# A change to a kernel

A Trainium2 kernel in raw Bass. Each change is traced through the code before it is run; then its result is given, and at the end why.

## The kernel

This version passes the check below. Parts that the changes do not touch are left out, as marked.

~~~python
import concourse.bass as bass
from concourse import mybir
from contextlib import ExitStack
F32 = mybir.dt.float32
F16 = mybir.dt.float16
I32 = mybir.dt.int32
ALU = mybir.AluOpType
ACT = mybir.ActivationFunctionType
AX = mybir.AxisListType.X
P = 128
D0 = 16
HID = 64
D = 128
TW = D0 + 2
WIDE = 56
SLOTS = 8
ET = 8
LN_EPS = 1e-5
FAR = 1 << 20
class Steps:
    def __init__(self, eng, sem):
        self.eng, self.sem, self.base, self.n, self.per = eng, sem, 0, 0, 0
# ... lines 23 to 29 left out
    def link(self, ins):
        ins.then_inc(self.sem, 1)
        self.n += 1
        self.eng.wait_ge(self.sem, self.base + self.n)
def spread(ap, n):
    return ap.unsqueeze(len(ap.shape)).to_broadcast([*ap.shape, n])
def along(ap, n):
    return ap.unsqueeze(1).to_broadcast([ap.shape[0], n, ap.shape[1]])
# ... lines 38 to 42 left out
def live_turns(eng, body, more_sb, n):
    more = eng.value_load(more_sb[0:1, 0:1], min_val=0, max_val=n - 1)
    body(0)
    if n > 1:
        with eng.Fori(1, n) as i:
            with eng.If(i <= more):
                body(i)
            eng.nop()
    return more
# ... lines 52 to 57 stand in the diff
        unit = 2 * WIDE
        self.S = -(-N // (P * unit)) * unit
        self.NP = P * self.S
        self.PAD = self.NP - 1
# ... lines 62 to 70 stand in the diff
        sb = lambda n, s, d: ctx.enter_context(nc.sbuf_tensor(n, s, d))
        sem = lambda n: ctx.enter_context(nc.semaphore(n))
        ends = sb("a_ends", [P, 2, L], I32)
        endf = sb("a_endf", [P, 2, L], F32)
        quo = sb("a_quo", [P, 2, L], F32)
        quo_i = sb("a_quo_i", [P, 2, L], I32)
# ... lines 77 to 82 left out
        base = sb("a_base", [P, 4], F32)
# ... lines 84 to 93 left out
        zero = sb("a_zero", [P, S * D0 // 4], F32)
# ... lines 95 to 97 left out
        ends_ready = sem("a_ends_ready"); ends_padded = sem("a_ends_padded"); zero_ready = sem("a_zero_ready")
        step = sem("a_step"); totals = sem("a_totals"); bases = sem("a_bases")
# ... lines 100 to 106 left out
        attr_ready = sem("a_attr_ready"); stored = sem("a_stored"); zeroed = sem("a_zeroed")
# ... lines 108 to 115 left out
        def _(sp):
            sp.wait_ge(ends_padded, 1)
            for a, v in enumerate((src, dst)):
                sp.dma_start(ends[0:full, a, :], v[0:full * L].rearrange("(p c) -> p c", c=L)).then_inc(ends_ready, 16)
                sp.dma_start(ends[full:full + 1, a, 0:rest], v[full * L:z.E].rearrange("(p c) -> p c", p=1)).then_inc(ends_ready, 16)
            sp.wait_ge(fill_ready, 1)
            sp.dma_start(T["edges"].rearrange("(p c) w -> p (c w)", p=P), fill[:, :]).then_inc(filled, 16)
            sp.wait_ge(zero_ready, 1)
            for name in ("acc_s", "acc_d"):
# ... lines 125 to 132 stand in the diff
            sp.wait_ge(items_ready, 1)
            def body(i):
                for h in range(2):
                    if not isinstance(i, int):
                        sp.wait_ge(hot_ready, i * (2 * ET) + (h - 1) * ET)
                    c = (2 * i + h) * ET
                    sp.dma_start(keyb[h][:, :, :], keys[:, bass.ds(c, ET), :]).then_inc(keyb_ready[h], 16)
                    if not isinstance(i, int):
                        sp.wait_ge(packed[h], i * (16 * ET))
                    sp.dma_start(itemb[h][:, :, :], item[:, bass.ds(c, ET), :]).then_inc(itemb_ready[h], 16)
# ... lines 143 to 152 left out
            sp.wait_ge(zeroed, 16 * 13)
        @block.gpsimd
        def _(pool):
            pool.memset(ends[:, :, :], z.PAD).then_inc(ends_padded, 1)
            pool.memset(fill[:, :], z.PAD).then_inc(fill_ready, 1)
            def scatter(h, n):
                pool.wait_ge(filled, 16)
                wait_apart(pool, itemb_ready[h], n, K["passed"])
                for j in range(ET):
                    pool.indirect_dma_start(
                        T["edges"][:, :], bass.IndirectOffsetOnAxis(ap=itemb[h][:, j, 0:1], axis=0),
                        itemb[h][:, j, 1:3], None, bounds_check=z.CAP - 1, oob_is_err=False,
                    ).then_inc(packed[h], 16)
            def body(i):
                for h in range(2):
                    scatter(h, 16 * (i + 1))
# ... lines 169 to 178 left out
        def _(dve):
            v = nc.vector
            st = Steps(dve, step)
            v.memset(zero[:, :], 0.0).then_inc(zero_ready, 1)
            v.memset(onesL[:, :], 1.0)
            st.link(v.memset(zero16[:, :], 0.0))
            dve.wait_ge(ends_ready, 64)
# ... lines 186 to 212 left out
            st.link(v.tensor_scalar(K["more"][:, :], count_i[:, 0:1], both.bit_length() - 1, None, ALU.logical_shift_right))
            v.tensor_copy(count_i[:, 1:2], K["more"][:, :]).then_inc(items_ready, 1)
            def hot(h, n, first):
                dve.wait_ge(keyb_ready[h], n)
                for j in range(ET):
                    q = j % 2
                    if not (first and h == 0 and j < 2):
                        dve.wait_ge(hot_used, hot.base + ET * h + j - 1)
                    v.tensor_scalar(hot_slot[q][:, 0, :], K["iota"][:, 0:S], keyb[h][:, j, 0:1], None, ALU.is_equal)
                    v.tensor_scalar(hot_slot[q][:, 1, :], K["iota"][:, 0:S], keyb[h][:, j, 1:2], None, ALU.is_equal)
                    v.tensor_scalar(hot_part[q][:, 0, :], K["iota"][:, 0:P], keyb[h][:, j, 2:3], None, ALU.is_equal)
                    v.tensor_scalar(hot_part[q][:, 1, :], K["iota"][:, 0:P], keyb[h][:, j, 3:4], None, ALU.is_equal)
                    last = v.tensor_scalar(hot_part[q][:, 2, :], K["iota"][:, 0:P], keyb[h][:, j, 3:4], keyb[h][:, j, 4:5], ALU.is_equal, ALU.mult)
                    last.then_inc(hot_ready, 1)
            def body(i):
                hot.base = i * (2 * ET)
                for h in range(2):
                    hot(h, 16 * (i + 1), isinstance(i, int))
# ... lines 231 to 241 left out
            v.tensor_scalar(root[:, 1, :], hist[:, 1, :], 1.0, None, ALU.add).then_inc(deg_ready, 1)
# ... lines 243 to 248 left out
            v.tensor_tensor(attr[:, :, 2:4].rearrange("p s a -> p a s"), hist[:, 0:2, :], root[:, :, :], ALU.mult).then_inc(attr_ready, 1)
        @block.tensor
        def _(pe):
# ... lines 252 to 254 left out
            t.matmul(psb[:, 1:2], K["ones"][:, :], count_f[:, 1:2], start=True, stop=True).then_inc(bases, 1)
            for j in range(6):
                t.matmul(ps[j][:, 0:half], zero16[:, :], K["iota"][:, 0:half], start=True, stop=False)
            def add(n, j):
# ... lines 259 to 265 left out
            def body(i):
                for j in range(2 * ET):
                    add(i * (2 * ET) + j + 1, j)
            turns(pe, body, TURN)
            if NB % 2:
                for j in range(ET):
                    add(TURN * 2 * ET + j + 1, j)
            for j in range(6):
                last = t.matmul(ps[j][:, 0:half], zero16[:, :], K["iota"][:, 0:half], start=False, stop=True)
            last.then_inc(hist_done, 1)
# ... lines 276 to 285 stand in the diff
        @block.gpsimd
# ... lines 287 to 293 stand in the diff
            for name in ("w_ref", "w_ref_out", "w_self_a", "w_self_b", "w_enc0"):
                last = v.memset(K[name][...], 0.0)
            last.then_inc(cleared, 1)
            v.memset(K["ones"][:, :], 1.0)
            v.memset(K["eps"][:, :], LN_EPS)
            dve.wait_ge(patterns, 1)
            v.tensor_copy(K["iota"][:, :], wide[:, :])
            v.tensor_copy(K["trash"][:, :], chan[:, :])
            v.tensor_scalar(K["ident"][:, :], diff[:, :], 0.0, None, ALU.is_equal)
            v.tensor_scalar(K["earlier"][:, :], diff[:, :], 0.0, None, ALU.is_lt)
            v.tensor_scalar(K["before"][:, :], diff[:, :], 0.0, None, ALU.is_gt).then_inc(made, 1)
        @block.sync
        def _(sp):
# ... lines 307 to 320 left out
            for j in range(SLOTS):
                rows = slice(D0 * j, D0 * (j + 1))
# ... lines 323 to 341 left out
def normalise(v, st, act_turn, x, sums, centred, square, out, width, n):
# ... lines 343 to 345 left out
    st.link(v.tensor_tensor(square, centred, centred, ALU.mult))
    v.tensor_reduce(sums[:, 2, :], square, AX, ALU.add).then_inc(act_turn[0], 1)
    st.eng.wait_ge(act_turn[1], n)
    st.link(v.reciprocal(sums[:, 3, :], sums[:, 3, :]))
    st.link(v.tensor_tensor(square, centred, spread(sums[:, 3, :], width), ALU.mult))
    return v.tensor_scalar(out, square, 0.0, None, ALU.max)
def phase_rows(nc, K, z, T):
# ... lines 353 to 359 stand in the diff
        centred = sb("b_centred", [P, W, D0], F32)
        square = sb("b_square", [P, W, D0], F32)
        sums = sb("b_sums", [P, 4, W], F32)
        loaded = [sem(f"b_loaded{h}") for h in range(2)]
        stored = [sem(f"b_stored{h}") for h in range(2)]
        step = sem("b_step"); ready = sem("b_ready"); var_ready = sem("b_var"); root_ready = sem("b_root")
# ... lines 366 to 370 left out
            def body(i):
                for h in range(2):
                    if not isinstance(i, int):
                        sp.wait_ge(ready, 2 * i + (h - 1))
                    sp.dma_start(xb[h][:, :, :], slots(T["x"], 2 * i + h)).then_inc(loaded[h], 16)
                    sp.dma_start(ab[h][:, :, :], slots(T["attr"], 2 * i + h)).then_inc(loaded[h], 16)
            turns(sp, body, TURN)
        @block.vector
        def _(dve):
            v = nc.vector
            st = Steps(dve, step)
            def body(i):
                st.begin(i)
                for h in range(2):
                    dve.wait_ge(loaded[h], 32 * i + 32)
                    if not isinstance(i, int):
                        dve.wait_ge(stored[h], 16 * i)
                    v.tensor_copy(row[h][:, :, D0:TW], ab[h][:, :, 0:2])
                    normalise(v, st, (var_ready, root_ready), xb[h][:, :, :], sums, centred[:, :, :],
                              square[:, :, :], row[h][:, :, 0:D0], D0, 2 * i + h + 1).then_inc(ready, 1)
            turns(dve, body, TURN)
        @block.scalar
        def _(act):
            def body(i):
                for h in range(2):
                    act.wait_ge(var_ready, 2 * i + h + 1)
                    nc.scalar.activation(sums[:, 3, :], sums[:, 2, :], ACT.Sqrt, bias=K["eps"][:, 0:1],
                                         scale=1.0 / D0).then_inc(root_ready, 1)
                    act.wait_ge(ready, 2 * i + h + 1)
                    act.dma_start(slots(T["rows"], 2 * i + h), row[h][:, :, :]).then_inc(stored[h], 16)
# ... lines 401 to 403 left out
def phase_reflect_edges(nc, K, z, T):
    B = ET * P
    with ExitStack() as ctx:
        sb = lambda n, s, d: ctx.enter_context(nc.sbuf_tensor(n, s, d))
        sem = lambda n: ctx.enter_context(nc.semaphore(n))
        ends = [sb(f"r_ends{h}", [P, ET, 2], I32) for h in range(2)]
        row = [sb(f"r_row{h}", [P, ET, 2, TW], F32) for h in range(2)]
        rowT = sb("r_rowT", [2 * TW, ET, P], F32)
# ... lines 412 to 421 stand in the diff
        msg = sb("r_msg", [P, ET, 2, D0], F32)
        inv = sb("r_inv", [P, ET, 2], F32)
        dot = sb("r_dot", [P, ET, 2], F32)
        coef = sb("r_coef", [P, ET], F32)
        total = [sb(f"r_total{h}", [P, 2, ET, D0], F32) for h in range(2)]
# ... lines 427 to 429 left out
        psR = ctx.enter_context(nc.psum_tensor("r_psR", [P, ET, P], F32))
        psS = ctx.enter_context(nc.psum_tensor("r_psS", [P, 2, ET, D0], F32))
        ends_ready = [sem(f"r_ends_ready{h}") for h in range(2)]
# ... lines 433 to 439 stand in the diff
        block = ctx.enter_context(nc.Block())
        rows_of = lambda t, k: t[bass.ds(k * B, B), :].rearrange("(p j) w -> p j w", j=ET)
        @block.sync
        def _(sp):
# ... lines 444 to 479 stand in the diff
            def body(i):
                for h in range(2):
                    k = 2 * i + h
                    pe.wait_ge(endf_ready, k + 1)
                    for a in range(2):
                        if not (isinstance(i, int) and h == 0 and a == 0):
                            pe.wait_ge(numbers_used, 2 * k + a)
                        for j in range(ET):
                            last = t.matmul(psR[:, j, :], endf[:, j, a:a + 1].to_broadcast([P, P]), K["ident"][:, :], start=True, stop=True)
                        last.then_inc(row_numbers, 1)
                    wait_apart(pe, rows_ready[h], (i + 1) * (32 * ET), K["passed"])
# ... lines 491 to 500 left out
                        last = t.matmul(psV[:, j, :], hid[:, j, :], K["w_ref_out"][:, :], start=True, stop=True)
                    last.then_inc(vec_ps, 1)
# ... lines 503 to 509 stand in the diff
        def _(act):
            def body(i):
                for h in range(2):
                    k = 2 * i + h
                    act.wait_ge(rowT_ps, k + 1)
                    nc.scalar.activation(rowT[:, :, :], psT[:, :, :], ACT.Copy).then_inc(rowT_ready, 1)
                    act.wait_ge(hid_ps, k + 1)
                    nc.scalar.activation(hid[:, :, :], psH[:, :, :], ACT.Relu, bias=K["b_ref"][:, 0:1]).then_inc(hid_ready, 1)
                    act.wait_ge(totals_ready, k + 1)
                    act.dma_start(rows_of(T["plan"], k), plan[h][:, :, :]).then_inc(planned[h], 16)
            more = live_turns(act, body, K["more"], z.PAIRS)
            for h in range(2):
                wait_apart(act, planned[h], more * 16 + 16, K["passed"])
        @block.vector
        def _(dve):
            v = nc.vector
            st = Steps(dve, step)
            def body(i):
                st.begin(i)
                for h in range(2):
                    k = 2 * i + h
                    dve.wait_ge(ends_ready[h], 16 * (i + 1))
                    if not isinstance(i, int):
                        dve.wait_ge(planned[h], 16 * i)
                        dve.wait_ge(added_to[0], i * (32 * ET) + (h - 1) * (16 * ET))
                        dve.wait_ge(added_to[1], i * (32 * ET) + (h - 1) * (16 * ET))
                    v.tensor_copy(endf[:, :, :], ends[h][:, :, :]).then_inc(endf_ready, 1)
# ... lines 537 to 558 stand in the diff
                    st.link(v.tensor_tensor(prod[:, :, :, :], vec[:, :, :, :], vec[:, :, :, :], ALU.mult))
                    st.link(v.tensor_reduce(inv[:, :, :], prod[:, :, :, :], AX, ALU.add))
                    st.link(v.tensor_scalar(inv[:, :, :], inv[:, :, :], 1e-24, None, ALU.max))
                    st.link(v.reciprocal(inv[:, :, :], inv[:, :, :]))
                    st.link(v.tensor_tensor(prod[:, :, :, :], vec[:, :, :, :], x, ALU.mult))
                    st.link(v.tensor_reduce(dot[:, :, :], prod[:, :, :, :], AX, ALU.add))
                    st.link(v.scalar_tensor_tensor(dot[:, :, :], dot[:, :, :], 2.0, inv[:, :, :], ALU.mult, ALU.mult))
# ... lines 566 to 573 left out
                    st.link(v.tensor_tensor(swap[:, :, :, :], swap[:, :, :, :], prod[:, :, :, :], ALU.subtract))
                    both = spread(coef[:, :], 2 * D0).rearrange("p j (a f) -> p j a f", a=2)
                    v.tensor_tensor(msg[:, :, :, :], swap[:, :, :, :], both, ALU.mult).then_inc(msg_ready, 1)
                    dve.wait_ge(sum_ps, k + 1)
                    v.tensor_copy(total[h][:, :, :, :], psS[:, :, :, :]).then_inc(totals_ready, 1)
            live_turns(dve, body, K["more"], z.PAIRS)
def phase_reflect_nodes(nc, K, z, T):
# ... lines 581 to 587 stand in the diff
        acc = [sb(f"n_acc{h}", [P, 2, W, D0], F32) for h in range(2)]
        feat = [sb(f"n_feat{h}", [P, W, D0], F32) for h in range(2)]
        hb = [sb(f"n_h{h}", [P, W, D0], F32) for h in range(2)]
# ... lines 591 to 604 left out
        step = sem("n_step"); ready = sem("n_ready"); var_ready = sem("n_var"); root_ready = sem("n_root")
# ... lines 606 to 611 left out
        def _(sp):
            def body(i):
                for h in range(2):
                    k = 2 * i + h
                    if not isinstance(i, int):
                        wait_apart(sp, stored[h], 32 * i, K["passed"])
                        wait_apart(sp, ready, 2 * i + (h - 1), K["passed"])
                    for to, name in ((row[h][:, :, :], "rows"), (xb[h][:, :, :], "x"), (ab[h][:, :, :], "attr"),
                                     (acc[h][:, 0, :, :], "acc_s"), (acc[h][:, 1, :, :], "acc_d")):
                        sp.dma_start(to, slots(T[name], k)).then_inc(loaded[h], 16)
# ... lines 622 to 652 left out
        def _(act):
            def body(i):
                for h in range(2):
# ... lines 656 to 665 left out
                    nc.scalar.activation(sums[:, 3, :], sums[:, 2, :], ACT.Sqrt, bias=K["eps"][:, 0:1], scale=1.0 / D0).then_inc(root_ready, 1)
# ... lines 667 to 673 left out
        def _(pool):
            def body(i):
                for h in range(2):
                    k = 2 * i + h
                    if not isinstance(i, int):
                        wait_apart(pool, hT_ps, 2 * i + (h - 1), K["passed"])
                    wait_apart(pool, loaded[h], 80 * (i + 1), K["passed"])
                    pool.tensor_copy(feat[h][:, :, :], row[h][:, :, 0:D0]).then_inc(packed, 1)
            turns(pool, body, TURN)
        @block.vector
        def _(dve):
# ... lines 685 to 687 left out
            def body(i):
                st.begin(i)
                for h in range(2):
# ... lines 691 to 697 left out
                    v.tensor_tensor(vec[:, :, :], psV[:, 0:W, :], along(bias, W), ALU.add).then_inc(vec_used, 1)
# ... lines 699 to 712 left out
                    for a in range(2):
                        st.link(v.tensor_tensor(y[:, :, :], y[:, :, :], acc[h][:, a, :, :], ALU.add))
                    st.link(v.scalar_tensor_tensor(xb[h][:, :, :], y[:, :, :], 0.0, xb[h][:, :, :], ALU.max, ALU.add))
                    normalise(v, st, (var_ready, root_ready), xb[h][:, :, :], sums, y[:, :, :], prod[:, :, :],
                              hb[h][:, :, :], D0, k + 1).then_inc(ready, 1)
            turns(dve, body, TURN)
def phase_encode(nc, K, z, T):
# ... lines 720 to 726 stand in the diff
        hid = [sb(f"e_hid{h}", [P, W, P], F32) for h in range(2)]
        feat = [sb(f"e_feat{h}", [P, W, D], F32) for h in range(2)]
        acc = [sb(f"e_acc{h}", [P, W, D], F32) for h in range(2)]
        psT = ctx.enter_context(nc.psum_tensor("e_psT", [P, P], F32))
        psH = ctx.enter_context(nc.psum_tensor("e_psH", [P, W, P], F32))
        psX = [ctx.enter_context(nc.psum_tensor(f"e_psX{h}", [P, W, D], F32)) for h in range(2)]
# ... lines 733 to 741 left out
            def body(i):
                for h in range(2):
                    if not isinstance(i, int):
                        sp.wait_ge(acc_ready, 2 * i + (h - 1))
                    sp.dma_start(hb[h][:, :, :], slots(T["h"], 2 * i + h)).then_inc(loaded[h], 16)
                    sp.dma_start(ab[h][:, :, :], slots(T["attr"], 2 * i + h)).then_inc(loaded[h], 16)
            turns(sp, body, TURN)
        @block.tensor
        def _(pe):
            t = nc.tensor
            def body(i):
                for h in range(2):
                    k = 2 * i + h
                    pe.wait_ge(loaded[h], 32 * (i + 1))
                    t.transpose(psT[:, :], hb[h][:, :, :].rearrange("p s f -> p (s f)"), K["ident"][:, :]).then_inc(hT_ps, 1)
# ... lines 757 to 768 left out
        def _(act):
            def body(i):
                for h in range(2):
                    k = 2 * i + h
                    act.wait_ge(hT_ps, k + 1)
                    nc.scalar.activation(hT[h][:, :], psT[:, :], ACT.Copy).then_inc(hT_ready, 1)
                    act.wait_ge(hid_ps, k + 1)
                    nc.scalar.activation(hid[h][:, :, :], psH[:, :, :], ACT.Relu, bias=K["b_enc0"][:, 0:1]).then_inc(hid_ready, 1)
                    act.wait_ge(acc_ready, k + 1)
                    act.dma_start(slots(T["feat"], k), feat[h][:, :, :]).then_inc(stored[h], 16)
                    act.dma_start(slots(T["acc"], k), acc[h][:, :, :]).then_inc(stored[h], 16)
# ... lines 780 to 783 left out
        def _(dve):
            v = nc.vector
            def body(i):
                for h in range(2):
                    k = 2 * i + h
                    dve.wait_ge(feat_ps, k + 1)
                    if not isinstance(i, int):
                        dve.wait_ge(stored[h], 32 * i)
                    v.tensor_tensor(feat[h][:, :, :], psX[h][:, :, :], along(K["b_enc1"][:, :], W), ALU.add).then_inc(feat_ready, 1)
                    dve.wait_ge(feat_ready, k + 1)
                    dve.wait_ge(loaded[h], 32 * (i + 1))
                    v.tensor_tensor(acc[h][:, :, :], feat[h][:, :, :], spread(ab[h][:, :, 3], D), ALU.mult).then_inc(acc_ready, 1)
            turns(dve, body, TURN)
def phase_spread(nc, K, z, T, layer):
    B = ET * P
    c = f"s{layer}_"
# ... lines 800 to 811 stand in the diff
        totals_ready = sem("totals_ready"); added = sem("added"); step = sem("step")
        block = ctx.enter_context(nc.Block())
# ... lines 814 to 850 stand in the diff
            def body(i):
                for h in range(2):
                    k = 2 * i + h
                    pe.wait_ge(plan_ready[h], 16 * (i + 1))
# ... lines 855 to 868 stand in the diff
        def _(dve):
            v = nc.vector
            def body(i):
                for h in range(2):
                    k = 2 * i + h
                    dve.wait_ge(numbers, k + 1)
# ... lines 875 to 881 stand in the diff
        def _(act):
            def body(i):
                for h in range(2):
                    k = 2 * i + h
                    if not isinstance(i, int):
                        act.wait_ge(added, i * (32 * ET) + (h - 1) * (16 * ET))
                    act.wait_ge(sum_ps, k + 1)
                    nc.scalar.activation(total[h][:, :, :], psS[:, :, :], ACT.Copy).then_inc(totals_ready, 1)
            live_turns(act, body, K["more"], z.PAIRS)
def phase_convolve(nc, K, z, T, layer, decode):
    S, W = z.S, SLOTS
# ... lines 893 to 899 stand in the diff
        ab = [sb(f"attr{h}", [P, W, 4], F32) for h in range(2)]
        new = [sb(f"new{h}", [P, W, D], F32) for h in range(2)]
        nacc = [sb(f"nacc{h}", [P, W, D], F32) for h in range(2)]
        accT = sb("accT", [P, W, P], F32)
        summed = sb("summed", [P, W, D], F32)
        norm = sb("norm", [P, W, D], F32)
# ... lines 906 to 910 left out
        step = sem("step"); accT_ps = sem("accT_ps"); accT_ready = sem("accT_ready"); prod_ps = sem("prod_ps")
# ... lines 912 to 926 left out
        def _(sp):
            def body(i):
                for h in range(2):
                    k = 2 * i + h
                    if not isinstance(i, int):
                        sp.wait_ge(ready, 2 * i + (h - 1))
                    sp.dma_start(acc[h][:, :, :], slots(T["acc"], k)).then_inc(loaded[h], 16)
                    sp.dma_start(feat[h][:, :, :], slots(T["feat"], k)).then_inc(loaded[h], 16)
                    sp.dma_start(ab[h][:, :, :], slots(T["attr"], k)).then_inc(loaded[h], 16)
                    if decode:
                        sp.dma_start(xb[h][:, :, :], slots(T["x"], k)).then_inc(loaded[h], 16)
# ... lines 938 to 970 left out
        def _(act):
            def body(i):
                for h in range(2):
# ... lines 974 to 977 left out
                    nc.scalar.activation(mean[:, 4, :], mean[:, 3, :], ACT.Sqrt, bias=K["eps"][:, 0:1]).then_inc(root_ready, 1)
# ... lines 979 to 986 left out
                    else:
                        act.dma_start(slots(T["feat"], k), new[h][:, :, :]).then_inc(stored[h], 16)
                        act.dma_start(slots(T["acc"], k), nacc[h][:, :, :]).then_inc(stored[h], 16)
# ... lines 990 to 993 left out
        def _(dve):
            v = nc.vector
            st = Steps(dve, step)
            def body(i):
                st.begin(i)
                for h in range(2):
# ... lines 1000 to 1005 left out
                    v.tensor_tensor(summed[:, :, :], summed[:, :, :], psY[:, :, :], ALU.add).then_inc(prod_used, 1)
# ... lines 1007 to 1016 left out
                    v.scalar_tensor_tensor(mean[:, 3, :], mean[:, 2, :], 1.0 / D, mean[:, 1, :], ALU.mult, ALU.add).then_inc(var_ready, 1)
# ... lines 1018 to 1024 left out
                    if not decode:
                        st.link(last)
                        v.tensor_tensor(nacc[h][:, :, :], new[h][:, :, :], spread(ab[h][:, :, 3], D), ALU.mult).then_inc(ready, 1)
                    else:
# ... lines 1029 to 1031 left out
                        v.tensor_tensor(ob[h][:, :, :], ob[h][:, :, :], psO[:, :, :], ALU.add).then_inc(ready, 1)
            turns(dve, body, TURN)
def phase_out(nc, z, T, out):
    with nc.semaphore("o_written") as written, nc.Block() as block:
# ... lines 1036 to 1039 left out
def gnn_kernel(nc, x, src, dst, w, out, stop=99):
    z = Shapes(x.shape[0], src.shape[0])
    T = {}
    for name, rows, width, dt in (
# ... lines 1044 to 1059 stand in the diff
            ("w_self_a", [P, SLOTS // 2, P], F32), ("w_self_b", [P, SLOTS // 2, P], F32),
            ("w_enc0", [P, SLOTS, D], F32), ("b_enc0", [P, 1], F32),
            ("w_enc1", [D, D], F32), ("b_enc1", [P, D], F32),
            ("w_conv", [D, D], F32), ("b_conv", [P, D], F32), ("ln_g", [P, D], F32), ("ln_b", [P, D], F32),
            ("w_dec0", [D, D], F32), ("b_dec0", [P, 1], F32), ("w_dec1", [D, D0], F32), ("b_dec1", [P, D0], F32),
        )}
        K["passed"] = ctx.enter_context(nc.semaphore("passed"))
# ... lines 1067 to 1102 left out
~~~

## The check

Each version is built for the chip and then run in the instruction-level simulator with its race detector on. The run must end, and the outputs must be finite and agree with the reference within bounds. A version can fail by a data race, a semaphore race, a deadlock, NaN or inf, wrong values, a read of memory that it has not written, or a refusal by the build. The simulator fills memory that was never written with NaN and refuses most reads of bytes that still belong to an earlier tile. The race detector takes semaphore waits and drains, with what follows from them, as order. Queue order serves between TensorE's matmuls and transposes, except in the row-tile case below; on another engine it does not order a compute instruction's write after an earlier compute instruction's read, whatever the distance. It also counts as data races, when nothing orders them, two engines on one PSUM bank and 32-partition quadrant, reads included; two matmuls from different row tiles of one tiling mode into one bank and quadrant; and two Pool instructions in which different Q7 cores both read or both write the same 16 partitions, the cores being counted from each operand's start partition. A wait on an engine's compute instruction covers its earlier compute instructions. Most reads of SBUF or PSUM bytes last written under another tensor's name are refused, padding included.

## Change 1, to the kernel above

~~~diff
--- before.py
+++ after.py
@@ -52,6 +52,16 @@
 def wait_apart(eng, sem, value, passed):
     eng.wait_ge(sem, value)
     eng.sem_inc(passed, 1)
+def cleared_after(nc, ctx, prefix=""):
+    made = []
+    def clear():
+        nc.clear_and_free_semaphores(made)
+        nc.all_engine_barrier()
+    ctx.callback(clear)
+    def sem(name):
+        made.append(nc.alloc_semaphore(prefix + name))
+        return made[-1]
+    return sem
 class Shapes:
     def __init__(self, N, E):
         self.N, self.E = N, E
@@ -62,9 +72,9 @@
         self.TRASH = self.NP
         self.L = -(-E // (P * ET)) * ET
         self.PAIRS = -(-E // (2 * ET * P))
-        self.CAP = self.PAIRS * 2 * ET * P
+        self.CAP = (self.PAIRS + 1) * 2 * ET * P
         assert N < self.NP and self.S % (2 * SLOTS) == 0 and self.S // 2 <= 512
-        assert self.NP + P < FAR and self.CAP < FAR
+        assert self.NP + 2 * P < FAR and self.CAP < FAR
 def phase_edges(nc, K, z, src, dst, T, x):
     S, L, half = z.S, z.L, z.S // 2
     with ExitStack() as ctx:
@@ -125,8 +135,8 @@
                 for q in range(4):
                     w = S * D0 // 4
                     sp.dma_start(T[name][0:z.NP, :].rearrange("(p s) f -> p (s f)", s=S)[:, q * w:(q + 1) * w], zero[:, :]).then_inc(zeroed, 16)
-                sp.dma_start(T[name][z.NP:z.NP + P, :], zero[:, 0:D0]).then_inc(zeroed, 16)
-            sp.dma_start(T["acc"][z.NP:z.NP + P, :], zero[:, 0:D]).then_inc(zeroed, 16)
+                sp.dma_start(T[name][z.NP:z.NP + 2 * P, :].rearrange("(p a) f -> p (a f)", a=2), zero[:, 0:2 * D0]).then_inc(zeroed, 16)
+            sp.dma_start(T["acc"][z.NP:z.NP + 2 * P, :].rearrange("(p a) f -> p (a f)", a=2), zero[:, 0:2 * D]).then_inc(zeroed, 16)
             sp.dma_start(T["x"][0:z.N, :], x[:, :]).then_inc(zeroed, 16)
             left = z.NP - z.N
             sp.dma_start(T["x"][z.N:z.NP, :].rearrange("(p c) f -> p (c f)", c=D0), zero[0:left // D0, 0:D0 * D0]).then_inc(zeroed, 16)
@@ -276,10 +286,10 @@
 def phase_constants(nc, K, z, w):
     with ExitStack() as ctx:
         sb = lambda n, s, d: ctx.enter_context(nc.sbuf_tensor(n, s, d))
-        sem = lambda n: ctx.enter_context(nc.semaphore(n))
+        sem = cleared_after(nc, ctx)
         wide = sb("c_wide", [P, max(z.S, P)], I32)
         diff = sb("c_diff", [P, P], I32)
-        chan = sb("c_chan", [P, 1], I32)
+        chan = sb("c_chan", [P, ET], I32)
         patterns = sem("c_patterns"); cleared = sem("c_cleared"); loaded = sem("c_loaded")
         made = sem("c_made")
         block = ctx.enter_context(nc.Block())
@@ -287,7 +297,7 @@
         def _(pool):
             pool.iota(wide[:, :], [[1, max(z.S, P)]], base=0, channel_multiplier=0)
             pool.iota(diff[:, :], [[1, P]], base=0, channel_multiplier=-1)
-            pool.iota(chan[:, :], [[0, 1]], base=z.TRASH, channel_multiplier=1).then_inc(patterns, 1)
+            pool.iota(chan[:, :], [[0, ET // 2], [P, 2]], base=z.TRASH, channel_multiplier=1).then_inc(patterns, 1)
         @block.vector
         def _(dve):
             v = nc.vector
@@ -353,7 +363,7 @@
     S, W = z.S, WIDE
     with ExitStack() as ctx:
         sb = lambda n, s, d: ctx.enter_context(nc.sbuf_tensor(n, s, d))
-        sem = lambda n: ctx.enter_context(nc.semaphore(n))
+        sem = cleared_after(nc, ctx)
         xb = [sb(f"b_x{h}", [P, W, D0], F32) for h in range(2)]
         ab = [sb(f"b_attr{h}", [P, W, 4], F32) for h in range(2)]
         row = [sb(f"b_row{h}", [P, W, TW], F32) for h in range(2)]
@@ -412,10 +422,13 @@
         hid = sb("r_hid", [P, ET, P], F32)
         endf = sb("r_endf", [P, ET, 2], F32)
         same = sb("r_same", [P, 2, ET, P], F32)
+        cross = sb("r_cross", [P, 2, ET // 2, P], F32)
         early = sb("r_early", [P, ET, P], F32)
+        met = sb("r_met", [P, ET // 2], F32)
         first = sb("r_first", [P, 2, ET], F32)
+        offset = sb("r_offset", [P, 2, ET], F32)
         target = [sb(f"r_target{h}", [P, 2, ET], I32) for h in range(2)]
-        plan = [sb(f"r_plan{h}", [P, ET, 4], F32) for h in range(2)]
+        plan = [sb(f"r_plan{h}", [P, ET, 3], F32) for h in range(2)]
         vec = sb("r_vec", [P, ET, 2, D0], F32)
         prod = sb("r_prod", [P, ET, 2, D0], F32)
         swap = sb("r_swap", [P, ET, 2, D0], F32)
@@ -433,7 +446,7 @@
         rows_ready = [sem(f"r_rows_ready{h}") for h in range(2)]
         planned = [sem(f"r_planned{h}") for h in range(2)]
         added_to = [sem(f"r_added_to{a}") for a in range(2)]
-        step = sem("r_step"); endf_ready = sem("r_endf_ready"); row_numbers = sem("r_row_numbers")
+        step = sem("r_step"); ends_used = sem("r_ends_used"); endf_ready = sem("r_endf_ready"); row_numbers = sem("r_row_numbers")
         numbers_used = sem("r_numbers_used"); rowT_ps = sem("r_rowT_ps"); rowT_ready = sem("r_rowT_ready")
         hid_ps = sem("r_hid_ps"); hid_ready = sem("r_hid_ready"); vec_ps = sem("r_vec_ps")
         msg_ready = sem("r_msg_ready"); sum_ps = sem("r_sum_ps"); totals_ready = sem("r_totals_ready")
@@ -444,36 +457,46 @@
             def body(i):
                 for h in range(2):
                     if not isinstance(i, int):
-                        sp.wait_ge(totals_ready, 2 * i + (h - 1))
+                        sp.wait_ge(ends_used, 2 * i + (h - 1))
                     sp.dma_start(ends[h][:, :, :], rows_of(T["edges"], 2 * i + h)).then_inc(ends_ready[h], 16)
             live_turns(sp, body, K["more"], z.PAIRS)
         @block.gpsimd
         def _(pool):
-            def gather(h, n):
-                wait_apart(pool, ends_ready[h], n, K["passed"])
+            def gather(h, j):
+                for a in range(2):
+                    pool.indirect_dma_start(row[h][:, j, a, :], None, T["rows"][:, :],
+                                            bass.IndirectOffsetOnAxis(ap=ends[h][:, j, a:a + 1], axis=0)
+                                            ).then_inc(rows_ready[h], 16)
+            def scatter(h, j, a):
+                pool.indirect_dma_start((T["acc_s"], T["acc_d"])[a][:, :],
+                                        bass.IndirectOffsetOnAxis(ap=target[h][:, a, j:j + 1], axis=0),
+                                        total[h][:, a, j, :], None, compute_op=ALU.add).then_inc(added_to[a], 16)
+            def turn(i, h, ahead):
+                k = 2 * i + h
+                wait_apart(pool, totals_ready, k + 1, K["passed"])
+                if ahead:
+                    wait_apart(pool, ends_ready[h], 16 * i + 32, K["passed"])
+                for u in range(ET // 2):
+                    for a in range(2):
+                        for j in (2 * u, 2 * u + 1):
+                            scatter(h, j, a)
+                    if ahead:
+                        gather(h, 2 * u)
+                        gather(h, 2 * u + 1)
+                    for a in range(2):
+                        wait_apart(pool, added_to[a], k * (16 * ET) + 32 * (u + 1), K["passed"])
+            more = pool.value_load(K["more"][0:1, 0:1], min_val=0, max_val=z.PAIRS - 1)
+            for h in range(2):
+                pool.wait_ge(ends_ready[h], 16)
                 for j in range(ET):
-                    for a in range(2):
-                        pool.indirect_dma_start(row[h][:, j, a, :], None, T["rows"][:, :],
-                                                bass.IndirectOffsetOnAxis(ap=ends[h][:, j, a:a + 1], axis=0)
-                                                ).then_inc(rows_ready[h], 16)
-            def scatter(h, n, k):
-                wait_apart(pool, totals_ready, n, K["passed"])
-                for j in range(ET):
-                    for a, acc in enumerate((T["acc_s"], T["acc_d"])):
-                        pool.indirect_dma_start(acc[:, :], bass.IndirectOffsetOnAxis(ap=target[h][:, a, j:j + 1], axis=0),
-                                                total[h][:, a, j, :], None, compute_op=ALU.add
-                                                ).then_inc(added_to[a], 16)
-                        if a == 1:
-                            for b in range(2):
-                                wait_apart(pool, added_to[b], k * (16 * ET) + 16 * (j + 1), K["passed"])
-            def body(i):
-                gather(0, 16 * (i + 1))
-                if not isinstance(i, int):
-                    scatter(1, 2 * i, 2 * i + (-1))
-                gather(1, 16 * (i + 1))
-                scatter(0, 2 * i + 1, 2 * i)
-            more = live_turns(pool, body, K["more"], z.PAIRS)
-            scatter(1, more * 2 + 2, more * 2 + 1)
+                    gather(h, j)
+            with pool.Fori(0, z.PAIRS - 1) as i:
+                with pool.If(i < more):
+                    for h in range(2):
+                        turn(i, h, True)
+                pool.nop()
+            for h in range(2):
+                turn(more, h, False)
         @block.tensor
         def _(pe):
             t = nc.tensor
@@ -503,7 +526,9 @@
                     pe.wait_ge(msg_ready, k + 1)
                     for a in range(2):
                         for j in range(ET):
-                            last = t.matmul(psS[:, a, j, :], same[:, a, j, :], msg[:, j, a, :], start=True, stop=True)
+                            last = t.matmul(psS[:, a, j, :], same[:, a, j, :], msg[:, j, a, :], start=True, stop=j % 2 == 1)
+                            if j % 2 == 0:
+                                last = t.matmul(psS[:, a, j, :], cross[:, a, j // 2, :], msg[:, j + 1, a, :], start=False, stop=True)
                     last.then_inc(sum_ps, 1)
             live_turns(pe, body, K["more"], z.PAIRS)
         @block.scalar
@@ -537,22 +562,29 @@
                     dve.wait_ge(endf_ready, k + 1)
                     for a in range(2):
                         dve.wait_ge(row_numbers, 2 * k + a + 1)
-                        v.tensor_tensor(same[:, a, :, :], psR[:, :, :], spread(endf[:, :, a], P), ALU.is_equal).then_inc(numbers_used, 1)
+                        v.tensor_tensor(same[:, a, :, :], psR[:, :, :], spread(endf[:, :, a], P), ALU.is_equal)
+                        even = psR[:, :, :].rearrange("p (u q) n -> p u q n", q=2)[:, :, 0, :]
+                        odd = endf[:, :, :].rearrange("p (u q) a -> p u q a", q=2)[:, :, 1, a]
+                        v.tensor_tensor(cross[:, a, :, :], even, spread(odd, P), ALU.is_equal).then_inc(numbers_used, 1)
                         dve.wait_ge(numbers_used, 2 * k + a + 1)
                         st.link(v.tensor_tensor(early[:, :, :], same[:, a, :, :], along(K["earlier"][:, :], ET), ALU.mult))
+                        v.tensor_reduce(met[:, :], cross[:, a, :, :], AX, ALU.max)
                         st.link(v.tensor_reduce(first[:, a, :], early[:, :, :], AX, ALU.max))
+                        late = first[:, a, :].rearrange("p (u q) -> p u q", q=2)[:, :, 1]
+                        st.link(v.tensor_tensor(late, late, met[:, :], ALU.max))
                     st.link(v.tensor_scalar(first[:, :, :], first[:, :, :], -1.0, 1.0, ALU.mult, ALU.add))
                     endt = endf[:, :, :].rearrange("p j a -> p a j")
-                    st.link(v.scalar_tensor_tensor(first[:, :, :], endt, K["trash"][:, 0:1], first[:, :, :], ALU.subtract, ALU.mult))
-                    st.link(v.tensor_scalar(first[:, :, :], first[:, :, :], K["trash"][:, 0:1], None, ALU.add))
-                    v.tensor_copy(target[h][:, :, :], first[:, :, :])
-                    v.tensor_copy(plan[h][:, :, 0].bitcast(I32), ends[h][:, :, 0])
-                    v.tensor_copy(plan[h][:, :, 1].bitcast(I32), first[:, 1, :])
-                    v.tensor_copy(plan[h][:, :, 2], endf[:, :, 1])
+                    trash = along(K["trash"][:, :], 2)
+                    st.link(v.tensor_tensor(offset[:, :, :], endt, trash, ALU.subtract))
+                    st.link(v.tensor_tensor(offset[:, :, :], offset[:, :, :], first[:, :, :], ALU.mult))
+                    st.link(v.tensor_tensor(offset[:, :, :], offset[:, :, :], trash, ALU.add))
+                    v.tensor_copy(target[h][:, :, :], offset[:, :, :])
+                    v.tensor_copy(plan[h][:, :, 0].bitcast(I32), offset[:, 1, :])
+                    v.tensor_copy(plan[h][:, :, 1], endf[:, :, 1])
                     dve.wait_ge(rows_ready[h], (i + 1) * (32 * ET))
                     x = row[h][:, :, :, 0:D0]
-                    v.tensor_tensor(plan[h][:, :, 3], row[h][:, :, 0, D0 + 1], row[h][:, :, 1, D0 + 1], ALU.mult)
-                    v.tensor_tensor(coef[:, :], row[h][:, :, 0, D0], row[h][:, :, 1, D0], ALU.mult)
+                    v.tensor_tensor(plan[h][:, :, 2], row[h][:, :, 0, D0 + 1], row[h][:, :, 1, D0 + 1], ALU.mult)
+                    v.tensor_tensor(coef[:, :], row[h][:, :, 0, D0], row[h][:, :, 1, D0], ALU.mult).then_inc(ends_used, 1)
                     dve.wait_ge(vec_ps, k + 1)
                     bias = along(K["b_ref_out"][:, :], ET).rearrange("p j (a f) -> p j a f", a=2)
                     st.link(v.tensor_tensor(vec[:, :, :, :], psV[:, :, :].rearrange("p j (a f) -> p j a f", a=2), bias, ALU.add))
@@ -581,7 +613,7 @@
     S, W, G = z.S, WIDE, WIDE // SLOTS
     with ExitStack() as ctx:
         sb = lambda n, s, d: ctx.enter_context(nc.sbuf_tensor(n, s, d))
-        sem = lambda n: ctx.enter_context(nc.semaphore(n))
+        sem = cleared_after(nc, ctx)
         xb = [sb(f"n_x{h}", [P, W, D0], F32) for h in range(2)]
         ab = [sb(f"n_attr{h}", [P, W, 4], F32) for h in range(2)]
         row = [sb(f"n_row{h}", [P, W, TW], F32) for h in range(2)]
@@ -720,7 +752,7 @@
     S, W = z.S, SLOTS
     with ExitStack() as ctx:
         sb = lambda n, s, d: ctx.enter_context(nc.sbuf_tensor(n, s, d))
-        sem = lambda n: ctx.enter_context(nc.semaphore(n))
+        sem = cleared_after(nc, ctx)
         hb = [sb(f"e_h{h}", [P, W, D0], F32) for h in range(2)]
         ab = [sb(f"e_attr{h}", [P, W, 4], F32) for h in range(2)]
         hT = [sb(f"e_hT{h}", [P, P], F32) for h in range(2)]
@@ -800,12 +832,15 @@
     with ExitStack() as ctx:
         sb = lambda n, s, d: ctx.enter_context(nc.sbuf_tensor(c + n, s, d))
         sem = lambda n: ctx.enter_context(nc.semaphore(c + n))
-        plan = [sb(f"plan{h}", [P, ET, 4], F32) for h in range(2)]
+        ends = [sb(f"ends{h}", [P, ET, 2], I32) for h in range(2)]
+        plan = [sb(f"plan{h}", [P, ET, 3], F32) for h in range(2)]
         row = [sb(f"row{h}", [P, ET, D], F32) for h in range(2)]
         same = sb("same", [P, ET, P], F32)
+        cross = sb("cross", [P, ET // 2, P], F32)
         total = [sb(f"total{h}", [P, ET, D], F32) for h in range(2)]
         psR = ctx.enter_context(nc.psum_tensor(c + "psR", [P, ET, P], F32))
         psS = ctx.enter_context(nc.psum_tensor(c + "psS", [P, ET, D], F32))
+        ends_ready = [sem(f"ends_ready{h}") for h in range(2)]
         plan_ready = [sem(f"plan_ready{h}") for h in range(2)]
         rows_ready = [sem(f"rows_ready{h}") for h in range(2)]
         numbers = sem("numbers"); same_ready = sem("same_ready"); sum_ps = sem("sum_ps")
@@ -814,37 +849,54 @@
         rows_of = lambda t, k: t[bass.ds(k * B, B), :].rearrange("(p j) w -> p j w", j=ET)
         @block.sync
         def _(sp):
-            def body(i):
-                for h in range(2):
-                    if not isinstance(i, int):
-                        sp.wait_ge(added, i * (32 * ET) + (h - 1) * (16 * ET))
+            def load_ends(i, h):
+                sp.dma_start(ends[h][:, :, :], rows_of(T["edges"], 2 * i + h)).then_inc(ends_ready[h], 16)
+            def body(i):
+                if isinstance(i, int):
+                    load_ends(0, 0)
+                    load_ends(0, 1)
+                for h in range(2):
+                    if not isinstance(i, int):
+                        wait_apart(sp, added, i * (32 * ET) + (h - 1) * (16 * ET), K["passed"])
                     sp.dma_start(plan[h][:, :, :], rows_of(T["plan"], 2 * i + h)).then_inc(plan_ready[h], 16)
-            live_turns(sp, body, K["more"], z.PAIRS)
+                    wait_apart(sp, rows_ready[h], i * (16 * ET) + 16 * ET, K["passed"])
+                    load_ends(i + 1, h)
+            more = live_turns(sp, body, K["more"], z.PAIRS)
+            for h in range(2):
+                wait_apart(sp, ends_ready[h], more * 16 + 32, K["passed"])
         @block.gpsimd
         def _(pool):
-            def gather(h, n, m):
-                if m is not None:
-                    pool.wait_ge(sum_ps, m)
-                wait_apart(pool, plan_ready[h], n, K["passed"])
+            def gather(h, j):
+                pool.indirect_dma_start(row[h][:, j, :], None, T["feat"][:, :],
+                                        bass.IndirectOffsetOnAxis(ap=ends[h][:, j, 0:1], axis=0)
+                                        ).then_inc(rows_ready[h], 16)
+            def scatter(h, j):
+                pool.indirect_dma_start(T["acc"][:, :], bass.IndirectOffsetOnAxis(ap=plan[h][:, j, 0:1].bitcast(I32), axis=0),
+                                        total[h][:, j, :], None, compute_op=ALU.add).then_inc(added, 16)
+            def turn(i, h, ahead):
+                k = 2 * i + h
+                wait_apart(pool, totals_ready, k + 1, K["passed"])
+                if ahead:
+                    wait_apart(pool, ends_ready[h], 16 * i + 32, K["passed"])
+                for u in range(ET // 2):
+                    scatter(h, 2 * u)
+                    scatter(h, 2 * u + 1)
+                    if ahead:
+                        gather(h, 2 * u)
+                        gather(h, 2 * u + 1)
+                    wait_apart(pool, added, k * (16 * ET) + 32 * (u + 1), K["passed"])
+            more = pool.value_load(K["more"][0:1, 0:1], min_val=0, max_val=z.PAIRS - 1)
+            for h in range(2):
+                pool.wait_ge(ends_ready[h], 16)
                 for j in range(ET):
-                    pool.indirect_dma_start(row[h][:, j, :], None, T["feat"][:, :],
-                                            bass.IndirectOffsetOnAxis(ap=plan[h][:, j, 0:1].bitcast(I32), axis=0)
-                                            ).then_inc(rows_ready[h], 16)
-            def scatter(h, n, k):
-                wait_apart(pool, totals_ready, n, K["passed"])
-                for j in range(ET):
-                    pool.indirect_dma_start(T["acc"][:, :], bass.IndirectOffsetOnAxis(ap=plan[h][:, j, 1:2].bitcast(I32), axis=0),
-                                            total[h][:, j, :], None, compute_op=ALU.add).then_inc(added, 16)
-                    wait_apart(pool, added, k * (16 * ET) + 16 * (j + 1), K["passed"])
-            def body(i):
-                first = isinstance(i, int)
-                gather(0, 16 * (i + 1), None if first else 2 * i + (-1))
-                if not first:
-                    scatter(1, 2 * i, 2 * i + (-1))
-                gather(1, 16 * (i + 1), None if first else 2 * i)
-                scatter(0, 2 * i + 1, 2 * i)
-            more = live_turns(pool, body, K["more"], z.PAIRS)
-            scatter(1, more * 2 + 2, more * 2 + 1)
+                    gather(h, j)
+            with pool.Fori(0, z.PAIRS - 1) as i:
+                with pool.If(i < more):
+                    for h in range(2):
+                        turn(i, h, True)
+                pool.nop()
+            for h in range(2):
+                turn(more, h, False)
         @block.tensor
         def _(pe):
             t = nc.tensor
@@ -855,14 +907,16 @@
                     if not (isinstance(i, int) and h == 0):
                         pe.wait_ge(same_ready, k)
                     for j in range(ET):
-                        last = t.matmul(psR[:, j, :], plan[h][:, j, 2:3].to_broadcast([P, P]), K["ident"][:, :], start=True, stop=True)
+                        last = t.matmul(psR[:, j, :], plan[h][:, j, 1:2].to_broadcast([P, P]), K["ident"][:, :], start=True, stop=True)
                     last.then_inc(numbers, 1)
                     pe.wait_ge(same_ready, k + 1)
                     pe.wait_ge(rows_ready[h], (i + 1) * (16 * ET))
                     if not (isinstance(i, int) and h == 0):
                         pe.wait_ge(totals_ready, k)
                     for j in range(ET):
-                        last = t.matmul(psS[:, j, :], same[:, j, :], row[h][:, j, :], start=True, stop=True)
+                        last = t.matmul(psS[:, j, :], same[:, j, :], row[h][:, j, :], start=True, stop=j % 2 == 1)
+                        if j % 2 == 0:
+                            last = t.matmul(psS[:, j, :], cross[:, j // 2, :], row[h][:, j + 1, :], start=False, stop=True)
                     last.then_inc(sum_ps, 1)
             live_turns(pe, body, K["more"], z.PAIRS)
         @block.vector
@@ -875,7 +929,9 @@
                     if not (isinstance(i, int) and h == 0):
                         dve.wait_ge(sum_ps, k)
                     for j in range(ET):
-                        last = v.tensor_scalar(same[:, j, :], psR[:, j, :], plan[h][:, j, 2:3], plan[h][:, j, 3:4], ALU.is_equal, ALU.mult)
+                        last = v.tensor_scalar(same[:, j, :], psR[:, j, :], plan[h][:, j, 1:2], plan[h][:, j, 2:3], ALU.is_equal, ALU.mult)
+                        if j % 2:
+                            last = v.tensor_scalar(cross[:, j // 2, :], psR[:, j - 1, :], plan[h][:, j, 1:2], plan[h][:, j, 2:3], ALU.is_equal, ALU.mult)
                     last.then_inc(same_ready, 1)
             live_turns(dve, body, K["more"], z.PAIRS)
         @block.scalar
@@ -893,7 +949,7 @@
     c = f"v{layer}_"
     with ExitStack() as ctx:
         sb = lambda n, s, d: ctx.enter_context(nc.sbuf_tensor(c + n, s, d))
-        sem = lambda n: ctx.enter_context(nc.semaphore(c + n))
+        sem = cleared_after(nc, ctx, c)
         ps = lambda n, s: ctx.enter_context(nc.psum_tensor(c + n, s, F32))
         feat = [sb(f"feat{h}", [P, W, D], F32) for h in range(2)]
         acc = [sb(f"acc{h}", [P, W, D], F32) for h in range(2)]
@@ -1044,16 +1100,16 @@
         ("x", z.NP, D0, F32), ("h", z.NP, D0, F32), ("out", z.NP, D0, F32),
         ("attr", z.NP, 4, F32),
         ("rows", z.NP, TW, F32),
-        ("acc_s", z.NP + P, D0, F32), ("acc_d", z.NP + P, D0, F32),
+        ("acc_s", z.NP + 2 * P, D0, F32), ("acc_d", z.NP + 2 * P, D0, F32),
         ("edges", z.CAP, 2, I32),
-        ("plan", z.CAP, 4, F32),
-        ("feat", z.NP, D, F32), ("acc", z.NP + P, D, F32),
+        ("plan", z.CAP, 3, F32),
+        ("feat", z.NP, D, F32), ("acc", z.NP + 2 * P, D, F32),
     ):
         T[name] = nc.dram_tensor("scratch_" + name, [rows, width], dt).ap()
     with ExitStack() as ctx:
         K = {name: ctx.enter_context(nc.sbuf_tensor("k_" + name, shape, dt)) for name, shape, dt in (
             ("iota", [P, max(z.S, P)], F16), ("ident", [P, P], F32), ("earlier", [P, P], F32),
-            ("before", [P, P], F32), ("ones", [P, P], F32), ("trash", [P, 1], F32), ("eps", [P, 1], F32),
+            ("before", [P, P], F32), ("ones", [P, P], F32), ("trash", [P, ET], F32), ("eps", [P, 1], F32),
             ("more", [P, 1], I32),
             ("w_ref", [64, P], F32), ("b_ref", [P, 1], F32),
             ("w_ref_out", [P, 2 * D0], F32), ("b_ref_out", [P, 2 * D0], F32),
~~~

### Trace

1. The hunks in order.
- `cleared_after`: allocates semaphores, then clears, frees and barriers from an `ExitStack` callback. Used in constants, rows, reflect_nodes, encode and convolve.
- `Shapes`: CAP grows by one pair (2048 rows); the FAR assert uses 2P.
- `phase_edges`: the tails of acc_s, acc_d and acc are zeroed over 2P rows.
- Constants: `chan` and `K["trash"]` become [P, 8], with a two-level iota.
- reflect_edges: `cross`, `met`, `offset` and `ends_used` are new; plan width is 3. Pool gets a new order, two scatters per accumulator in flight. PE adds cross matmuls, DVE builds cross masks.
- spread: `ends`, `ends_ready`, `cross`; SP prefetches ends; pool, PE and DVE change alike.
- DRAM: acc tensors have NP+2P rows, plan has 3 columns.

2. `cleared_after`. `sem = cleared_after(nc, ctx)` registers its callback before `block` is entered, so by LIFO the block exits first, then buffers are released, then the clear and `all_engine_barrier()`. Can a clear meet a late wait or increment? Waits lie inside the block, so the clear follows them if block exit joins the engines. Printed DMA loads are waited: encode `loaded[h]` at 32(i+1), rows at 32i+32, nodes at 80(i+1). The final waits on `stored` are in left-out lines (401 to 403, 667 to 673, 780 to 783, 990 to 993). An engine increment nobody waits for, such as `made` in the constants, rests on the block's exit drain, which is not printed. No printed line shows a fault; a residue remains.

3. Zeroing. `T[name][z.NP:z.NP + 2 * P, :]` as (p a) f gives [128, 32]; the source is `zero[:, 0:2 * D0]`, also 32. For acc, 256 columns are needed; `zero` has S*16/4 ≥ 448 since S ≥ 112. DMA count is 2*(4+1)+1+1+1 = 13, matching `16 * 13`. Trash rows are initialised before accumulation.

4. Trash. Iota `[[0, 4], [P, 2]]` yields 8 values, NP+p for even columns and NP+128+p for odd. The counts multiply to the 8 columns of `chan`. The largest value is below NP+256 < 2^20, exact in fp32. `v.tensor_copy(K["trash"]...)` follows the `patterns` wait.

5. Edges rows. `fill` goes over all of T["edges"], so its left-out width must be derived from CAP; its declaration is not printed. SP in spread reads at most pair PAIRS: (2*PAIRS+1)*1024+1024 = CAP. In bounds, and the fill DMA names those rows.

6. Reflect DVE mask arithmetic. psR[p,j,n] = end of edge n in column j. `cross[p,u,n]` = (end_even[n] == end_odd[p]). As lhsT it gives even edge n the sum of odd messages with the same end. `met[p,u]` marks an odd edge matched by an even one, and `late` = max(late, met) sends it to trash. Thus an end present in both columns is added once, by its first even edge, with both sums. An end only in the odd column goes from its first odd edge. Values agree with the one-column scheme.

7. Orders on DVE. `cross` carries `numbers_used`, waited at 2k+a+1 before `early` and `met` read. The `met` reduce has no link, but the next reduce is linked and a wait covers earlier instructions; `late` follows. The next `met` write follows the linked `late`. PE overwrites psR only after `numbers_used`, now on the later of the two psR reads. `offset` steps are linked; its next write at k+1 comes after many links. `cross` is rewritten after `dve.wait_ge(sum_ps, k + 1)` of the previous turn. The Vector operands start at partition 0, with only one PSUM tensor input each.

8. Reflect semaphores, by hand. Preamble: 16 gathers for h=0, 16 for h=1, each after `ends_ready[h]` 16. Turn 0 waits totals_ready 1 and ends_ready[0] 32. The SP load behind that needs ends_used 1 (i=1, h=0: 2-1), which the `coef` instruction of k=0 raises after rows_ready[0] 256. It precedes totals_ready 1, so no cycle. Middle k=5 (i=2,h=1): ends_ready[1] 64 needs SP at i=3, ends_used 6, raised by DVE in k=5. Last: `turn(more, h, False)` asks for no ends. Each turn issues 8 scatters per accumulator, 128; waits are k*128+32..128. DVE at k asks (k-1)*128, scatters 0..k-2, freeing `target[h]` and `total[h]`.

9. Could an ambiguous count arise? In each added_to[a] two DMAs are in flight and the wait demands both in full; nothing further is issued before it. rows_ready[h] gains its next 256 only after totals_ready, behind both PE's and DVE's waits on the earlier 256. ends_ready[h] gains its next 16 only after ends_used, behind the pool wait that preceded the gathers. The Trainium skill's DMA page warns that two in-flight DMAs sharing a semaphore can fill each other's partial counts; none is used.

10. Two accumulating scatters on one tensor: do they touch one row? The same page warns that an accumulate loses a concurrent write of the same bytes and that indices must be unique. Within a column, first edges are unique and trash is per partition. Between 2u and 2u+1, step 6 removes shared ends and step 4 separates the trash rows. Would the detector count the whole tensor? Phase edges already issues eight indirect writes to `T["edges"]` on `packed[h]` without waits between them, so disjoint rows are not treated as conflicting there. Pad edges all use NP-1 and are merged likewise.

11. Row buffers: the gather for k+2 into row[h] is issued after totals_ready k+1, behind PE and DVE reads of row[h]. Ends are overwritten only after rows_ready completed the gathers.

12. PE accumulation. Even j: `start=True, stop=False`, then cross `start=False, stop=True`; odd j: one closed group. Reflect psS is 1 KiB, in one bank. The next start clears the bank's bits only after the previous group is finished, so no partial sum is lost under the skill's PSUM page. TensorE order holds them.

13. Spread flow. SP body(0): ends(0,0), ends(0,1), plan(0), wait rows_ready[0] 128, ends(1,0), plan(1), wait rows_ready[1] 128, ends(1,1). Pool's preamble gathers supply both 128s. Turn 0 needs ends_ready[0] 32: present. SP i=1,h=0 waits added 128, from turn 0; rows_ready[0] 256 comes from turn 0's gathers; then ends(2,0), which turn 2 awaits as 48. Middle and last trips repeat this. At i=more SP loads pair more+1 and waits `more * 16 + 32`. No cycle. plan[h] is overwritten after added (k+1)*128 for load k+2, hence after scatter k.

14. Spread masks: `cross` from psR[:, j-1], dst of odd j and weight of odd j; PE multiplies by row[h][:, j+1]. Weight belongs to the odd source edge: correct. The final `last` is the cross instruction at j=7. Plan column 0 is the integer target, 1 the dst, 2 the weight; readers use `0:1`, `1:2`, `2:3` accordingly. Gather uses ends column 0, the source as before.

15. `pool.Fori(0, z.PAIRS - 1)`: with PAIRS=1 the loop is empty, and the old guard `if n > 1` is absent. The check's sizes are not printed, so this stays a small risk. Waits with `more` reuse arithmetic already applied to `i` and `more`. Growth in SBUF is about 4 KiB in reflect, small.

16. Weighing: no certain fault. The riskiest new access is the pair of in-flight accumulates on one accumulator, closed by `v.tensor_tensor(late, late, met[:, :], ALU.max)` and the odd trash rows. Remaining risks are the semaphore clear against block exit, the empty loop and the unseen `fill` size. The forecast is a pass.

Verdict before the run: it passes the check (chance of passing: 77 in 100).

### Result

The version passed the check.

## Why change 1 passed

A near version failed with a semaphore race:

~~~text
SemaphoreRace: SP (I-139) waits for semaphore $102 a_ends_padded >= 1 but is not ordered after Pool (I-134) (cleared it to 0), which can make it false again: on hardware the wait may pass before that, after it, or never.
~~~

From that version to this one:

~~~diff
--- before.py
+++ after.py
@@ -55,5 +55,8 @@
 def cleared_after(nc, ctx, prefix=""):
     made = []
-    ctx.callback(lambda: nc.clear_and_free_semaphores(made))
+    def clear():
+        nc.clear_and_free_semaphores(made)
+        nc.all_engine_barrier()
+    ctx.callback(clear)
     def sem(name):
         made.append(nc.alloc_semaphore(prefix + name))
~~~

The change lets phases hand their semaphores back cleared: `cleared_after` runs `nc.clear_and_free_semaphores(made)` when the `ExitStack` unwinds. A later phase may then receive the same hardware semaphore under a new name. The easiest place to break is therefore the first wait of the next phase, on an engine other than the one that cleared.

The near version had only the clear. Its message says SP (I-139) waits for `$102 a_ends_padded >= 1` but is not ordered after Pool (I-134), which cleared it to 0. The wait is `sp.wait_ge(ends_padded, 1)` in `phase_edges`. The clear is likely the one leaving `phase_constants`, since the call order is left out. With no order between them, SP can test the semaphore before or after the clear, so a stale count could satisfy the wait or be wiped.

`nc.all_engine_barrier()` after the clear, still inside the callback, makes every engine wait for Pool's clear before the next phase begins. It is the only difference between the versions.

The rule, that a wait must be ordered after an earlier clear that can make it false again, comes from the message. The paired accumulates are guarded separately: `late` takes the max with `met`, and the two columns of a pair have separate trash rows.

The trace in hindsight. Steps 6 and 10 decided the data side: shared ends merge into the even column, and trash rows differ between the paired columns. Step 2 named the callback and the barrier but asked only about late waits and increments inside the phase. It never considered the freed number being reused by the next phase, which is the risk the near version exposes.



The pass settles, for the simulator and at the sizes tested, step 2's doubt about block exit and step 5's unseen `fill` width. Step 15's empty-loop doubt stays open, since no printed line shows that PAIRS = 1 was run. Steps 2 and 5 rested on left-out lines. Step 10's inference about the detector came from plain indirect writes, not accumulating ones.

To carry over. When a change clears and frees semaphores between phases for reuse, check that every engine that may wait on the reused number is ordered after the clear, not only that the clear follows the old phase's waits.
